# A change to a kernel

A Trainium2 kernel in raw Bass. Each change is traced through the code before it is run; then its result is given, and at the end why.

## The inputs

From the reference program:

~~~python
kernel_name = 'mk_early_fusion_embed_d1_tok_img4096_r4_28623c'
~~~

The reference program's inputs, by name, type and shape:

~~~text
x: float32 [8, 128, 64, 2]
x_txt: int32 [8, 512]
L0_tok_log_dt: float32 [128]
L0_tok_B: float32 [128, 64, 2]
L0_tok_inv_A_real: float32 [128, 64]
L0_tok_A_imag: float32 [128, 64]
L0_txt_char_codebook: float32 [64, 1024]
L0_attn_weight: float32 [1024, 1024]
L0_attn_mask: int32 [1024, 1024]
L0_ffn_base_packed: int32 [1024, 512]
L0_ffn_scales: float32 [1024, 1]
L0_ffn_w_ortho: float32 [1024, 1024]
~~~

## The kernel

This version passes the check below. Parts that the changes do not touch are left out, as marked.

~~~python
from contextlib import ExitStack
import concourse.bass as bass
from concourse import mybir
ALU = mybir.AluOpType
ACT = mybir.ActivationFunctionType
AX = mybir.AxisListType
F32 = mybir.dt.float32
F16 = mybir.dt.float16
I32 = mybir.dt.int32
P = 128
EPS = 1e-5
DECAY = 0.95
TOP = float(2 ** 15)
ZS = 1024.0
EXPONENT = 0x7F800000
MAGIC = 12582912.0
LOG2E = 1.4426950408889634
LN2_HI, LN2_LO = 0.693359375, -2.12194440e-4
INV_2PI = 0.15915494309189535
PI2_A = 6.28125
PI2_B = round((6.283185307179586 - PI2_A) * 2 ** 21) / 2 ** 21
PI2_C = 6.283185307179586 - PI2_A - PI2_B
PI_DOWN = 3.1415925
RSQRT = 1597463007.0 + 14 * 2.0 ** 23
EXP_POLY = [1 / 5040, 1 / 720, 1 / 120, 1 / 24, 1 / 6, 0.5, 1.0, 1.0]
def fusion_kernel(nc, x, x_txt, log_dt, B, inv_A_real, A_imag, codebook, weight, mask,
                  packed, scales, ortho, out):
    CH, H, N, _ = x.shape
    NB, T = x_txt.shape
    V, D = codebook.shape
    KT = D // P
    HD = D // 2
    TILES = T // P
    CW = 2 * P
    H2 = H // 2
    HG = 8
    GROUPS = H2 // HG
    LOGS = 10
    CONSTS = 12
    LA = 7
    assert D == 1024 and V == 64 and 2 * V == P and N == 64 and H == P
    assert TILES == 4 and CH % 4 == 0 and GROUPS == NB == 8
    with ExitStack() as ctx:
        def sb(name, shape, dt):
            return ctx.enter_context(nc.sbuf_tensor(name, shape, dt))
        def ps(name, shape, dt):
            return ctx.enter_context(nc.psum_tensor(name, shape, dt))
        def sem(name):
            return ctx.enter_context(nc.semaphore(name))
        w1 = [sb(f"w1_{n}", [P, KT, D], F16) for n in ("hi", "lo")]
        w2 = [sb(f"w2_{n}", [P, KT, D], F16) for n in ("hi", "lo")]
# ... lines 52 to 55 left out
        hrow = [sb(f"hrow{n}", [P, D], F32) for n in range(TILES)]
# ... lines 57 to 59 left out
        z_rows = [z_parts[:, n, :] for n in range(2)]
# ... lines 61 to 89 left out
        norm = sb("norm", [P, H2], F32)
        bn = [sb(f"bn{n}", [P, 2, 6], F32) for n in range(2)]
        mv = [sb(f"mv{n}", [P, 2], F32) for n in range(2)]
        ln = [sb(f"ln{n}", [P, 8], F32) for n in range(2)]
        U = sb("U", [P, HG, 2, P], F32)
        Ut = sb("Ut", [P, HG, 2, P // 2], F32)
        Y = sb("Y", [P, HG, 2, KT, CH], F32)
        Yb = sb("Yb", [P, HG, 2, 2, KT * CH], F32)
        C = sb("C", [P, CH, 2, H2], F32)
# ... lines 99 to 102 left out
        psT = ps("psT", [P, 2, HD], F32)
# ... lines 104 to 107 left out
        def w2_nat(r):
            return hrow[2 + r][:, :] if r < 2 else w1_nat[:, r - 2, :]
# ... lines 110 to 112 left out
        w2hi_i = w2[0][:, :, :].rearrange("p a b -> p (a b)").bitcast(I32)
        w2lo_i = w2[1][:, :, :].rearrange("p a b -> p (a b)").bitcast(I32)
        MB = 3
# ... lines 116 to 124 left out
        NT = LOGS * H2
        uf = U[:, :, :, :].rearrange("p a b c -> p (a b c)")
        yf = Yb[:, :, :, :, :].rearrange("p a b c d -> p (a b c d)")
        tmp = [uf[:, n * NT:(n + 1) * NT] for n in range(3)] + [yf[:, n * NT:(n + 1) * NT] for n in range(3)]
# ... lines 129 to 144 left out
        nibbles, w2_built, w2_squared = (sem(n) for n in ("nibbles", "w2_built", "w2_squared"))
# ... lines 146 to 155 left out
        hhi_ready, hrow_ready, z_ready, zhi_ready, zlo_ready = (
            sem(n) for n in ("hhi_ready", "hrow_ready", "z_ready", "zhi_ready", "zlo_ready"))
        h_turned, z_turned = [sem("h_turned0"), sem("h_turned1")], sem("z_turned")
        turn_allowed = sem("turn_allowed")
        ln_step = [sem("ln1_step"), sem("ln2_step")]
        std_ready = [sem("std1_ready"), sem("std2_ready")]
        LNS, LN_VAR, LN_OUT = 8, 3, 8
        pool_step = sem("pool_step")
        base_ready, norm_ready, sines = sem("base_ready"), sem("norm_ready"), sem("sines")
        uy_ready, kmm_done, tok_ready, kmax_ready, tok_scaled = (
            sem(n) for n in ("uy_ready", "kmm_done", "tok_ready", "kmax_ready", "tok_scaled"))
        def after(eng, s, count):
            if not isinstance(count, int) or count > 0:
                eng.wait_ge(s, count)
        NBT = NB + CH // TILES
        def text_batch(g):
            return not isinstance(g, int) or g < NB
        def makes(g, j):
            if not isinstance(g, int):
                return "text"
            q = 2 * g + j // 2 + 1
            return "text" if q < 2 * NB else "token" if q < 2 * NBT else None
        def group_of(g, j):
            if isinstance(g, int) and g >= NB - 1:
                return NB - 1 if (g, j) == (NB - 1, 1) else None
            return g if j == 3 else None
        def whole(eng, tile):
            for j in range(TILES):
                tile(0, j)
            with eng.Fori(1, NB - 1) as g:
                for j in range(TILES):
                    tile(g, j)
            for g in range(NB - 1, NBT):
                for j in range(TILES):
                    tile(g, j)
        def columns(par, d):
            return s32[par][:, d if par == 0 else d % 4, :]
        def turn_bank(l, m):
            return (psT if m % 4 < 2 else (psB, psA)[l])[:, m % 2, :]
        block = ctx.enter_context(nc.Block())
        @block.sync
        def _(sp):
            def load_idx(g, par):
                if isinstance(g, int):
                    row = x_txt[g:g + 1, 0:CW] if par == 0 else x_txt[g:g + 1, CW - 2:T]
                else:
                    row = x_txt[bass.ds(g, 1), 0:CW] if par == 0 else x_txt[bass.ds(g, 1), CW - 2:T]
                sp.dma_start(idx[par][:, :], row.broadcast_to([P, row.shape[1]])).then_inc(ld_idx[par], 16)
            def turn_h(par, half):
                part = slice(4 * half, 4 * half + 4)
                for rows, cols in zip(h_rows, (s_hi[par], s_lo[par])):
                    sp.dma_start_transpose(out=rows[:, part, :, :].rearrange("p a b c -> p (a b) c"),
                                           in_=cols[:, part, :].rearrange("p a b -> p (a b)"))\
                        .then_inc(h_turned[half], 16)
            def turn_z(i, z_cols):
                sp.wait_ge(zlo_ready, i + 1)
                sp.sem_inc(turn_allowed, 1)
                if z_cols is not z_last:
                    after(sp, l2_done, 2 * i)
                    sp.sem_inc(turn_allowed, 1)
                for cols, rows in zip(z_cols, z_rows):
                    sp.dma_start_transpose(out=cols[:, :, :], in_=rows).then_inc(z_turned, 16)
            for half in range(2):
                sp.dma_start(cb_nat[half * V:(half + 1) * V, :], codebook).then_inc(ld_cb, 16)
            load_idx(0, 0)
            load_idx(0, 1)
# ... lines 222 to 235 left out
            for r in range(KT):
                after(sp, mask_summed, r - MB + 1)
                sp.dma_start(mk[r % MB], mask[r * P:(r + 1) * P, :]).then_inc(ld_mk[r % MB], 16)
                sp.dma_start(w1_nat[:, r, :], weight[r * P:(r + 1) * P, :]).then_inc(ld_w[r], 16)
            sp.dma_start(w2hi_i.rearrange("p (r k) -> p r k", r=KT), packed.rearrange("(r p) k -> p r k", p=P)).then_inc(ld_pk, 16)
            def load_ortho(r):
                sp.dma_start(w2_nat(r), ortho[r * P:(r + 1) * P, :]).then_inc(ld_or[r], 16)
            for r in range(2):
                load_ortho(r)
            for half in range(2):
                sp.wait_ge(lo_ready, 4 * half + 4)
                turn_h(0, half)
            for r in range(2, KT):
                if r in (2, 6):
                    sp.wait_ge(w_turned[0], KT if r == 2 else 2 * KT)
                load_ortho(r)
            def text_out(g, j):
                rows = slice(H + j * P, H + (j + 1) * P)
                return out[g, rows, :] if isinstance(g, int) else \
                    out[bass.ds(g, 1), rows, :].rearrange("a p d -> (a p) d")
            def store(g, j):
                i = TILES * g + j
                sp.wait_ge(out_ready, 2 * i + 2)
                dst = out[TILES * (g - NB) + j, 0:H, :] if isinstance(g, int) and g >= NB else text_out(g, j)
                sp.dma_start(dst, hrow[j][:, :]).then_inc(stored[j], 16)
            def tile(g, j):
                i, q = TILES * g + j, 2 * g + j // 2
                if not (isinstance(g, int) and g == 0 and j == 0):
                    turn_z(i - 1, (z_hi, z_lo))
                if j % 2 == 0 and (not isinstance(g, int) or g < NB - 1):
                    sp.wait_ge(hot_ready, 2 * g + j // 2 + 1)
                    load_idx(g + 1, j // 2)
                if j >= 2:
                    store(g, j - 2)
                elif not isinstance(g, int) or g > 0:
                    store(g - 1, j + 2)
                if j % 2 == 1 and makes(g, j) is not None:
                    sp.wait_ge(hrow_ready, i + 1)
                    for half in range(2):
                        sp.wait_ge(lo_ready, KT * (q + 1) + 4 * half + 4)
                        sp.sem_inc(turn_allowed, 1)
                        turn_h((j // 2 + 1) % 2, half)
# ... lines 278 to 284 left out
        def _(pe):
            def lay_row(n, col, bank):
                pe.wait_ge(col_ready, n)
                pe.matmul(bank[0:1, 0, 0:P], col, ident[:, :], start=True, stop=True).then_inc(row_laid, 1)
            def spread_top(n, bank):
                pe.wait_ge(top_ready, n)
                pe.matmul(bank[:, 1, 0:1], ones[0:1, :], one_max[0:1, 0:1], start=True, stop=True)\
                    .then_inc(top_spread, 1)
            def gather(q, d, par):
                n = KT * q + d
                if d == 0:
                    pe.wait_ge(hot_ready, q + 1)
                after(pe, prod_ready, n)
                pe.matmul(psG[:, 0, 0:CW], cb[:, 1 + d * P:1 + (d + 1) * P], hot[par][:, 1:CW + 1],
                          start=True, stop=True)
                pe.matmul(psG[:, 0, CW:2 * CW], cb[:, d * P:(d + 1) * P], hot[par][:, 0:CW],
                          start=True, stop=True).then_inc(c12_done, 1)
                after(pe, enc_ready, n)
                pe.matmul(psG[:, 1, 0:CW], cb[:, 2 + d * P:2 + (d + 1) * P], hot[par][:, 2:CW + 2],
                          start=True, stop=True).then_inc(c0_done, 1)
            def product1(j, h, k):
                off = (j % 2) * P
                hi, lo = s_hi[j // 2][:, k, off:off + P], s_lo[j // 2][:, k, off:off + P]
                wh, wl = (w[:, k, h * HD:(h + 1) * HD] for w in w1)
                pe.matmul(psA[:, h, :], hi, wh, start=(k == 0), stop=False)
                pe.matmul(psA[:, h, :], hi, wl, start=False, stop=False)
                mm = pe.matmul(psA[:, h, :], lo, wh, start=False, stop=(k == KT - 1))
                if k == KT - 1:
                    mm.then_inc(l1_done, 1)
            def layer1(q, i, j, h):
                after(pe, h1_ready, 2 * (i - 1) + h + 1)
                for k in range(KT):
                    if j % 2 == 0 and h == 0:
                        pe.wait_ge(hi_ready, KT * q + k + 1)
                        pe.wait_ge(lo_ready, KT * q + k + 1)
                    product1(j, h, k)
            def product2(h, k, z_cols):
                wh, wl = (w[:, k, h * HD:(h + 1) * HD] for w in w2)
                pe.matmul(psB[:, h, :], z_cols[0][:, k, :], wh, start=(k == 0), stop=False)
                pe.matmul(psB[:, h, :], z_cols[0][:, k, :], wl, start=False, stop=False)
                mm = pe.matmul(psB[:, h, :], z_cols[1][:, k, :], wh, start=False, stop=(k == KT - 1))
                if k == KT - 1:
                    mm.then_inc(l2_done, 1)
            def layer2(i, h, z_cols):
                after(pe, out_ready, 2 * (i - 1) + h + 1)
                if h == 0:
                    pe.wait_ge(z_turned, 32 * (i + 1))
                for k in range(KT):
                    product2(h, k, z_cols)
            def token_group(g):
                pe.wait_ge(uy_ready, g + 1)
                for u in range(HG):
                    for ri in range(2):
                        mm = pe.matmul(psT[:, u // 4, (u % 4) * P:(u % 4 + 1) * P], U[:, u, ri, :],
                                       Yb[:, u, ri, :, :].rearrange("p a b -> p (a b)"),
                                       start=(ri == 0), stop=(ri == 1))
                    if u % 4 == 3:
                        mm.then_inc(kmm_done, 1)
            def turn_weights(l, nat, before, product):
                for m in range(2 * KT + 3):
                    if m < 2 * KT:
                        half, k = m // KT, m % KT
                        before(m)
                        after(pe, w_lo[l], m - 3)
                        for u in range(4):
                            mm = pe.transpose(turn_bank(l, m)[:, u * P:(u + 1) * P],
                                              nat(half * 4 + u)[:, k * P:(k + 1) * P], ident[:, :])
                        mm.then_inc(w_turned[l], 1)
                    if m >= 3:
                        pe.wait_ge(w_lo[l], m - 2)
                        product((m - 3) // KT, (m - 3) % KT)
            pe.wait_ge(consts, CONSTS)
            lay_row(1, cs[:, 0:1], psA)
            spread_top(1, psA)
            pe.wait_ge(sig_ready, 1)
            for j in range(TILES):
# ... lines 361 to 366 left out
            for n in range(2):
                pe.transpose(psT[:, 0, n * H2:(n + 1) * H2], ai_nat[:, n * P:(n + 1) * P], small)
            for n in range(2):
                mm = pe.transpose(psT[:, 0, (2 + n) * H2:(3 + n) * H2],
                                  b_nat[:, 0:2 * P].rearrange("p (m r) -> p m r", r=2)[:, :, n], small)
            mm.then_inc(tok_turned, 1)
            for half in range(2):
                for m in range(CH):
                    c, ri = half * (CH // 2) + m // 2, m % 2
# ... lines 376 to 380 left out
            for r in range(KT):
                pe.wait_ge(mask_summed, r + 1)
                if r < 2:
                    pe.wait_ge(tok_taken, 2)
                after(pe, mask_read, r - 1)
                pe.matmul(psT[:, r % 2, 0:32], blocks[:, :], mred[:, r % 2, :], start=True, stop=True)\
                    .then_inc(mask_spread, 1)
                if r < KT - 1:
                    gather(0, r + 1, 0)
            lay_row(2, ws[0][:, 0:1], psA)
            spread_top(2, psA)
            pe.wait_ge(centred, KT)
            pe.wait_ge(mask_read, KT)
            pe.wait_ge(tok_taken, 3)
            pe.wait_ge(sig_read, 1)
            pe.wait_ge(lo_ready, KT)
            turn_weights(0, lambda r: w1_nat[:, r, :], lambda m: None, lambda h, k: product1(0, h, k))
            def before_w2(m):
                if m % KT == 0:
                    pe.wait_ge(w2_built, 4 * (m // KT) + 4)
                if m == 2:
                    pe.wait_ge(h1_ready, 4)
            def tile(g, j):
                i, q, kind = TILES * g + j, 2 * g + j // 2, makes(g, j)
                def slot(s):
                    if kind == "text":
                        gather(q + 1, 4 * (j % 2) + s, (j // 2 + 1) % 2)
                first, w2_turns = (isinstance(g, int) and (g, j) == (0, n) for n in range(2))
                second = not (first or w2_turns)
                slot(0)
                if first:
                    layer1(0, 1, 1, 0)
                elif second:
                    layer1(q, i, j, 0)
                if w2_turns:
                    lay_row(3, ws[1][:, 0:1], psT)
                slot(1)
                if first:
                    layer1(0, 1, 1, 1)
                elif second:
                    layer1(q, i, j, 1)
                if w2_turns:
                    spread_top(3, psT)
                    pe.wait_ge(w_scaled[1], 1)
                    pe.wait_ge(z_turned, 32)
                    turn_weights(1, w2_nat, before_w2, lambda h, k: product2(h, k, (z_hi, z_lo)))
                slot(2)
                if second:
                    layer2(i - 1, 0, (z_hi, z_lo))
                group = group_of(g, j)
                if group is not None:
                    token_group(group)
                slot(3)
                if second:
                    layer2(i - 1, 1, (z_hi, z_lo))
                if group is not None:
                    pe.wait_ge(tok_ready, 2 * group + 2)
                if isinstance(g, int) and (g, j) == (NB - 1, 1):
                    lay_row(4, ks[:, 0:1], psT)
                    spread_top(4, psT)
                    pe.wait_ge(tok_scaled, 1)
            whole(pe, tile)
            last = TILES * NBT - 1
            layer2(last, 0, z_last)
            layer2(last, 1, z_last)
        @block.scalar
        def _(act):
            def gathered(n):
                act.wait_ge(c12_done, n + 1)
                after(act, prod_ready, n)
                act.activation(c1s[:, :], psG[:, 0, 0:CW], ACT.Identity, scale=cs[:, 8:9]).then_inc(c1_ready, 1)
            def high(n, par, d, made, m):
                act.wait_ge(made, m + 1)
                act.activation(s_hi[par][:, d, :], columns(par, d), ACT.Copy).then_inc(hi_ready, 1)
            def ortho_square(r):
                act.wait_ge(ld_or[r], 16)
                after(act, w2_squared, r)
                act.activation(junk, w2_nat(r), ACT.Square, accum_out=squares[:, 1, r:r + 1])\
                    .then_inc(w2_squared, 1)
            PREPARE = {0: (2, 3), 1: (4, 5), 2: (6, 7)}
            def weights_high_part(l, w, m):
                half, k = m // KT, m % KT
                act.wait_ge(w_turned[l], m + 1)
                act.activation(w[0][:, k, half * HD:(half + 1) * HD], turn_bank(l, m), ACT.Identity,
                               scale=ws[l][:, 1:2]).then_inc(w_hi[l], 1)
            def rows_high(g, q, j, i, col):
                for half in range(2):
                    act.wait_ge(h_turned[half], 32 * (q + 1))
                after(act, stored[j], 16 * g)
                act.activation(hrow[j].rearrange("p (a b) -> p a b", a=KT), h_rows[0][:, :, j % 2, :], ACT.Identity,
                               scale=rowscale[:, col:col + 1]).then_inc(hhi_ready, 1)
            def std(l, i):
                act.wait_ge(ln_step[l], LNS * i + LN_VAR)
                act.activation(ln[l][:, 5:6], mv[l][:, 1:2], ACT.Sqrt, bias=eps[:, :])\
                    .then_inc(std_ready[l], 1)
            act.wait_ge(cb_scaled, 1)
            act.activation(cb[:, 2:D + 2], cb_nat[:, :], ACT.Identity, scale=cs[:, 3:4]).then_inc(cb_hi, 1)
            act.activation(cb[:, 0:2], cb_nat[:, D - 2:D], ACT.Identity, scale=cs[:, 3:4]).then_inc(cb_hi, 1)
            act.wait_ge(tok_turned, 1)
            act.activation(ein[:, 1, :], psT[:, 0, 0:H2], ACT.Copy)
            act.activation(prm[:, :, :].rearrange("p a b -> p (a b)"), psT[:, 0, H2:4 * H2], ACT.Copy)\
                .then_inc(tok_taken, 1)
            for half in range(2):
                act.wait_ge(tok_turned, 2 + half)
                act.activation(C[:, half * 4:(half + 1) * 4, :, :].rearrange("p a b c -> p (a b c)"),
                               (psT if half == 0 else psB)[:, 1, :], ACT.Copy).then_inc(tok_taken, 1)
            gathered(0)
            for r in range(KT):
# ... lines 489 to 495 left out
                act.wait_ge(w1_squared, r + 1)
                act.activation(w1_nat[:, r, :], w1_nat[:, r, :], ACT.Identity, bias=nmean[:, r:r + 1])\
                    .then_inc(centred, 1)
            for r in range(2):
                ortho_square(r)
            act.wait_ge(w_scaled[0], 1)
            for m in range(2 * KT):
                if m == 5:
                    rows_high(0, 0, 0, 0, 0)
                elif m == 11:
                    std(0, 0)
                weights_high_part(0, w1, m)
            def tile(g, j):
                i, q, kind = TILES * g + j, 2 * g + j // 2, makes(g, j)
                text, par = text_batch(g), (j // 2 + 1) % 2
                col = j if text else TILES
                def slot_in(s):
                    d = 4 * (j % 2) + s
                    if kind == "text":
                        gathered(KT * (q + 1) + d)
                    elif kind == "token":
                        c = 2 * (q + 1 - 2 * NB)
                        act.wait_ge(tok_scaled, 1)
                        act.wait_ge(l1_done, 2 * i)
                        act.wait_ge(lo_ready, KT * (q + 1) + d - 3)
                        act.activation(columns(par, d), tok[:, d, c:c + 2, :].rearrange("p a b -> p (a b)"),
                                       ACT.Identity, scale=ks[:, 1:2]).then_inc(tok_copied, 1)
                def slot_out(s):
                    d = 4 * (j % 2) + s
                    if kind == "text":
                        high(KT * (q + 1) + d, par, d, scanned, KT * (q + 1) + d)
                    elif kind == "token":
                        high(KT * (q + 1) + d, par, d, tok_copied, KT * (q + 1 - 2 * NB) + d)
                def prepare(s):
                    if isinstance(g, int) and g == 0 and j == 0:
                        for r in PREPARE.get(s, ()):
                            ortho_square(r)
                slot_in(0)
                if not (isinstance(g, int) and g == 0 and j == 0):
                    rows_high(g, q, j, i, col)
                slot_out(0)
                if not (isinstance(g, int) and g == 0 and j == 0):
                    std(0, i)
                prepare(0)
                slot_in(1)
                slot_out(1)
                prepare(1)
                if isinstance(g, int) and g == 0 and j == 1:
                    act.wait_ge(base_ready, 1)
                    act.activation(tmp[3], tmp[0], ACT.Sin)
                    act.activation(tmp[4], tmp[0], ACT.Sin, scale=0.5).then_inc(sines, 1)
                if isinstance(g, int) and g == 0 and j == 1:
                    act.wait_ge(w_scaled[1], 1)
                    for m in range(2 * KT):
                        weights_high_part(1, w2, m)
                slot_in(2)
                std(1, i)
                slot_out(2)
                prepare(2)
                act.wait_ge(ln_step[1], LNS * i + LN_OUT)
                after(act, zlo_ready, i)
                act.activation(z[:, :], hrow[j][:, :], ACT.Identity, bias=ln[1][:, 4:5],
                               scale=ln[1][:, 3:4]).then_inc(z_ready, 1)
                after(act, z_turned, 32 * i)
                act.wait_ge(z_ready, i + 1)
                act.activation(z_rows[0], z[:, :], ACT.Copy, scale=ZS).then_inc(zhi_ready, 1)
                slot_in(3)
                slot_out(3)
                prepare(3)
                group = group_of(g, j)
                if group is not None:
                    for b in range(2):
                        act.wait_ge(kmm_done, 2 * group + b + 1)
                        first = HG * group + 4 * b
                        act.activation(
                            tok_heads[:, :, :, bass.ds(first, 4)].rearrange("p m a u -> p u a m"),
                            psT[:, b, :].rearrange("p (u a m) -> p u a m", u=4, a=2), ACT.Copy)\
                            .then_inc(tok_ready, 1)
            whole(act, tile)
        @block.vector
        def _(dve):
            steps = [0]
            def link(ins):
                steps[0] += 1
                ins.then_inc(dstep, 1)
                dve.wait_ge(dstep, steps[0])
            def power_of_two(out, in_):
                link(dve.tensor_scalar(out.bitcast(I32), in_.bitcast(I32), EXPONENT, None, ALU.bitwise_and))
            def spread_max(n, bank):
                dve.wait_ge(row_laid, n)
                dve.tensor_reduce(one_max[0:1, 0:1], bank[0:1, 0, 0:P], AX.X, ALU.max).then_inc(top_ready, 1)
                dve.wait_ge(top_spread, n)
            def weight_scale(l):
                w = ws[l]
                spread_max(2 + l, (psA, psT)[l])
                link(dve.tensor_scalar(w[:, 3:4], (psA, psT)[l][:, 1, 0:1], 1e-30, None, ALU.max))
                link(dve.tensor_scalar(w[:, 4:5].bitcast(I32), w[:, 3:4].bitcast(I32), 1, None,
                                       ALU.logical_shift_right))
                link(dve.tensor_scalar(w[:, 5:6].bitcast(I32), w[:, 4:5].bitcast(I32), -1.0, RSQRT,
                                       ALU.mult, ALU.add))
                dve.tensor_scalar(w[:, 1:2].bitcast(I32), w[:, 5:6].bitcast(I32), EXPONENT, None,
                                  ALU.bitwise_and).then_inc(w_scaled[l], 1)
                dve.wait_ge(w_scaled[l], 1)
                link(dve.reciprocal(w[:, 2:3], w[:, 1:2]))
                if l == 1:
                    link(dve.tensor_scalar(w[:, 7:8], w[:, 2:3], 1.0 / ZS, None, ALU.mult))
            def weights_low(l, w, between):
                for m in range(2 * KT):
                    half, k = m // KT, m % KT
                    between(m)
                    dve.wait_ge(w_hi[l], m + 1)
                    part = slice(half * HD, (half + 1) * HD)
                    dve.scalar_tensor_tensor(out=w[1][:, k, part], in0=turn_bank(l, m), scalar=ws[l][:, 1:2],
                                             in1=w[0][:, k, part], op0=ALU.mult, op1=ALU.subtract)\
                        .then_inc(w_lo[l], 1)
            def one_hot(q, par):
                cols = CW if par == 0 else CW + 2
                loaded = 16 * (q // 2 + 1) if isinstance(q, int) else 16 * batch_of[0]
                dve.wait_ge(ld_idx[par], loaded)
                after(dve, c0_done, KT * (q - 1))
                dve.tensor_scalar(hot[par][:, CW + 2 - cols:CW + 2], idx[par][:, :], pidf[:, 0:1], None,
                                  ALU.is_equal).then_inc(hot_ready, 1)
# ... lines 618 to 634 left out
            def low(n, par, d):
                dve.wait_ge(hi_ready, n + 1)
                dve.tensor_tensor(s_lo[par][:, d, :], columns(par, d), s_hi[par][:, d, :], ALU.subtract)\
                    .then_inc(lo_ready, 1)
# ... lines 639 to 670 left out
            link(dve.tensor_scalar(rowscale[:, 0:TILES], psB[:, 0, :].rearrange("p (j t) -> p j t", j=TILES)[:, :, 0],
                                   cs[:, 7:8], None, ALU.mult))
            dve.reciprocal(rowscale[:, 0:TILES], rowscale[:, 0:TILES]).then_inc(sig_read, 1)
            for r in range(KT):
                dve.wait_ge(ld_mk[r % MB], 16 * (r // MB + 1))
                after(dve, mask_spread, r - 1)
                dve.tensor_reduce(mred[:, r % 2, :], mk[r % MB].rearrange("p (b w) -> p b w", w=32), AX.X,
                                  ALU.add).then_inc(mask_summed, 1)
                encode(0, r, 0, None)
                dve.wait_ge(mask_spread, r + 1)
                after(dve, masked, r - 1)
                dve.tensor_scalar(bmask[:, r % 2, :], psT[:, r % 2, 0:32], 0.0, None, ALU.is_gt)\
                    .then_inc(mask_read, 1)
                dve.wait_ge(mask_read, r + 1)
# ... lines 685 to 695 left out
            dve.tensor_reduce(ws[0][:, 0:1], squares[:, 0, :], AX.X, ALU.max).then_inc(col_ready, 1)
            weight_scale(0)
            dve.wait_ge(sig_read, 1)
            link(dve.tensor_scalar(rowcoef[:, 0:TILES], rowscale[:, 0:TILES], ws[0][:, 2:3], None, ALU.mult))
            def build(r):
                dve.wait_ge(w2_squared, r + 1)
                pair = w2_nat(r).rearrange("p (m b) -> p m b", b=2)
                for b, nib in enumerate((w2lo_i, w2hi_i)):
                    ins = dve.scalar_tensor_tensor(out=pair[:, :, b], in0=nib[:, r * HD:(r + 1) * HD],
                                                   scalar=sc28[:, r:r + 1], in1=pair[:, :, b],
                                                   op0=ALU.mult, op1=ALU.add)
                ins.then_inc(w2_built, 1)
            BUILD = {(0, 0): (0, 1), (0, 1): (2, 3), (0, 2): (4, 5), (0, 3): (6, 7)}
            def normalise(l, i, scale_col):
                w, s, base = ln[l], ln_step[l], LNS * i
                dve.wait_ge(std_ready[l], i + 1)
                if l == 1:
                    after(dve, z_ready, i)
                dve.reciprocal(w[:, 1:2], w[:, 5:6]).then_inc(s, 1)
                dve.wait_ge(s, base + 5)
                dve.scalar_tensor_tensor(out=w[:, 2:3], in0=w[:, 1:2], scalar=w[:, 1:2], in1=w[:, 0:1],
                                         op0=ALU.mult, op1=ALU.mult).then_inc(s, 1)
                dve.wait_ge(s, base + 6)
                dve.scalar_tensor_tensor(out=w[:, 3:4], in0=w[:, 2:3], scalar=1.5, in1=w[:, 1:2],
                                         op0=ALU.add, op1=ALU.mult).then_inc(s, 1)
                dve.wait_ge(s, base + 7)
                if l == 0:
                    dve.tensor_tensor(w[:, 4:5], w[:, 3:4], scale_col, ALU.mult).then_inc(s, 1)
                else:
                    dve.scalar_tensor_tensor(out=w[:, 4:5], in0=w[:, 3:4], scalar=-1.0, in1=mv[1][:, 0:1],
                                             op0=ALU.mult, op1=ALU.mult).then_inc(s, 1)
            def statistics(l, i, j):
                s, base = ln_step[l], LNS * i
                for h in range(2):
                    if l == 0:
                        dve.wait_ge(hrow_ready, i + 1)
                    else:
                        dve.wait_ge(h1_ready, 2 * i + h + 1)
                    dve.bn_stats(bn[l][:, h, :], hrow[j][:, h * HD:(h + 1) * HD]).then_inc(s, 1)
                dve.wait_ge(s, base + 2)
                dve.memset(ln[l][:, 6:7], 0.0)
                dve.bn_aggr(mv[l][:, :], bn[l][:, :, :].rearrange("p a b -> p (a b)")).then_inc(s, 1)
                dve.wait_ge(s, base + 3)
                dve.tensor_scalar(ln[l][:, 0:1], mv[l][:, 1:2], EPS, -0.5, ALU.add, ALU.mult).then_inc(s, 1)
            def finish(i, j, h):
                dve.wait_ge(l2_done, 2 * i + h + 1)
                part = hrow[j][:, h * HD:(h + 1) * HD]
                dve.scalar_tensor_tensor(out=part, in0=psB[:, h, :], scalar=ws[1][:, 7:8], in1=part,
                                         op0=ALU.mult, op1=ALU.add).then_inc(out_ready, 1)
            def z_low(i):
                dve.wait_ge(zhi_ready, i + 1)
                dve.scalar_tensor_tensor(out=z_rows[1], in0=z[:, :], scalar=ZS, in1=z_rows[0],
                                         op0=ALU.mult, op1=ALU.subtract).then_inc(zlo_ready, 1)
            def rows_low(j, i, col):
                dve.wait_ge(hhi_ready, i + 1)
                rows = hrow[j].rearrange("p (a b) -> p a b", a=KT)
                dve.scalar_tensor_tensor(out=rows, in0=h_rows[1][:, :, j % 2, :], scalar=rowscale[:, col:col + 1],
                                         in1=rows, op0=ALU.mult, op1=ALU.add).then_inc(hrow_ready, 1)
            def residual(i, j, h):
                if h == 0:
                    dve.wait_ge(ln_step[0], LNS * i + LN_OUT)
                dve.wait_ge(l1_done, 2 * i + h + 1)
                part = hrow[j][:, h * HD:(h + 1) * HD]
                dve.scalar_tensor_tensor(out=part, in0=psA[:, h, :], scalar=ln[0][:, 4:5], in1=part,
                                         op0=ALU.mult, op1=ALU.add).then_inc(h1_ready, 1)
            def between(m):
                if m == 3:
                    one_hot(1, 1)
                    dve.wait_ge(ld_sc, 16)
                    dve.tensor_scalar(sc28[:, :], sc[:, :], 2.0 ** -28, None, ALU.mult).then_inc(nibbles, 1)
                elif m == 5:
                    dve.wait_ge(ld_pk, 16)
                    dve.tensor_scalar(w2hi_i, w2hi_i, 0x88, None, ALU.bitwise_xor).then_inc(nibbles, 1)
                elif m == 7:
                    rows_low(0, 0, 0)
                elif m == 9:
                    statistics(0, 0, 0)
                elif m == 11:
                    dve.wait_ge(nibbles, 2)
                    dve.tensor_scalar(w2lo_i, w2hi_i, 28, None, ALU.logical_shift_left).then_inc(nibbles, 1)
                elif m == 13:
                    normalise(0, 0, rowcoef[:, 0:1])
                    residual(0, 0, 0)
            weights_low(0, w1, between)
            dve.wait_ge(nibbles, 3)
            dve.tensor_scalar(w2hi_i, w2hi_i, 4, 28, ALU.logical_shift_right, ALU.logical_shift_left)\
                .then_inc(nibbles, 1)
            dve.wait_ge(nibbles, 4)
            def tile(g, j):
                i, q, kind = TILES * g + j, 2 * g + j // 2, makes(g, j)
                text, par = text_batch(g), (j // 2 + 1) % 2
                first = isinstance(g, int) and g == 0
                batch_of[0] = g + 2
                def slot_in(s):
                    if kind == "text":
                        encode(q + 1, 4 * (j % 2) + s, par, i)
                def slot_out(s):
                    if kind is not None:
                        low(KT * (q + 1) + 4 * (j % 2) + s, par, 4 * (j % 2) + s)
                def build_some(s):
                    if first:
                        for r in BUILD.get((j, s), ()):
                            build(r)
                if not first or j >= 2:
                    finish(i - 2, (j + 2) % 4, 1)
                slot_in(0)
                col = j if text else TILES
                if not first or j > 0:
                    rows_low(j, i, col)
                    statistics(0, i, j)
                slot_out(0)
                build_some(0)
                if not first or j > 0:
                    normalise(0, i, rowcoef[:, col:col + 1])
                if first and j == 1:
                    dve.wait_ge(w2_squared, KT)
                    link(dve.tensor_scalar(sq8[:, :], sc[:, :], 8.0, None, ALU.mult))
                    link(dve.tensor_tensor(sq8[:, :], sq8[:, :], sq8[:, :], ALU.mult))
                    link(dve.tensor_tensor(sq8[:, :], sq8[:, :], squares[:, 1, :], ALU.add))
                    dve.tensor_reduce(ws[1][:, 0:1], sq8[:, :], AX.X, ALU.max).then_inc(col_ready, 1)
                if not first or j > 0:
                    residual(i, j, 0)
                slot_in(1)
                slot_out(1)
                build_some(1)
                if first and j == 1:
                    dve.wait_ge(base_ready, 1)
                    dve.reciprocal(norm[:, :], norm[:, :]).then_inc(norm_ready, 1)
                residual(i, j, 1)
                statistics(1, i, j)
                if first and j == 1:
                    weight_scale(1)
                    weights_low(1, w2, lambda m: None)
                slot_in(2)
                normalise(1, i, None)
                slot_out(2)
                build_some(2)
                if j % 2 == 1 and (not isinstance(g, int) or q + 2 < 2 * NB):
                    one_hot(q + 2, j // 2)
                if not first or j >= 1:
                    finish(i - 1, (j + 3) % 4, 0)
                z_low(i)
                slot_in(3)
                slot_out(3)
                build_some(3)
                group = group_of(g, j)
                if group is not None:
                    dve.wait_ge(tok_ready, 2 * group + 2)
                    dve.tensor_reduce(kmax[:, bass.ds(group, 1)], tok_heads[:, :, :, bass.ds(HG * group, HG)],
                                      AX.XYZ, ALU.max, apply_absolute_value=True).then_inc(kmax_ready, 1)
                if isinstance(g, int) and (g, j) == (NB - 1, 1):
                    dve.wait_ge(kmax_ready, GROUPS)
                    dve.tensor_reduce(ks[:, 0:1], kmax[:, :], AX.X, ALU.max).then_inc(col_ready, 1)
                    spread_max(4, psT)
                    link(dve.tensor_scalar(ks[:, 2:3], psT[:, 1, 0:1], 1e-30, None, ALU.max))
                    link(dve.reciprocal(ks[:, 3:4], ks[:, 2:3]))
                    link(dve.tensor_scalar(ks[:, 3:4], ks[:, 3:4], TOP, None, ALU.mult))
                    power_of_two(ks[:, 1:2], ks[:, 3:4])
                    link(dve.reciprocal(rowscale[:, TILES:TILES + 1], ks[:, 1:2]))
                    dve.tensor_tensor(rowcoef[:, TILES:TILES + 1], rowscale[:, TILES:TILES + 1], ws[0][:, 2:3],
                                      ALU.mult).then_inc(tok_scaled, 1)
            whole(dve, tile)
            last = TILES * NBT - 1
            finish(last - 1, 2, 1)
            finish(last, 3, 0)
            finish(last, 3, 1)
        @block.gpsimd
        def _(pool):
            made = [0]
            def const(ins):
                made[0] += 1
                ins.then_inc(consts, 1)
                pool.wait_ge(consts, made[0])
# ... lines 869 to 874 left out
            const(pool.memset(eps[:, :], EPS))
            for half in range(2):
                const(pool.iota(pid[half * V:(half + 1) * V, :], pattern=[[0, 1]], base=0, channel_multiplier=1))
            const(pool.tensor_copy(pidf[:, :], pid[:, :]))
            const(pool.memset(blocks[:, :], 1.0))
# ... lines 880 to 887 left out
            def link(ins):
                count[0] = count[0] + 1
                ins.then_inc(pool_step, 1)
                pool.wait_ge(pool_step, count[0])
            def ts(out, in_, s1, op0, s2=None, op1=ALU.bypass):
                link(pool.tensor_scalar(out, in_, s1, s2, op0, op1) if s2 is not None
                     else pool.tensor_scalar(out, in_, s1, None, op0))
            def tt(out, a, b, op):
                link(pool.tensor_tensor(out, a, b, op))
# ... lines 897 to 930 left out
            tt(tmp[1][:, 0:H2], ai, ai, ALU.mult)
            pool.tensor_tensor(norm[:, :], norm[:, :], tmp[1][:, 0:H2], ALU.add).then_inc(base_ready, 1)
            pool.wait_ge(sines, 1)
            zr, zi = (zp[:, n, :, :].rearrange("p a b -> p (a b)") for n in range(2))
            tt(tmp[4], tmp[4], tmp[4], ALU.mult)
# ... lines 936 to 948 left out
            tt(fi, t0, t1, ALU.add)
            pool.wait_ge(norm_ready, 1)
            tt(fr, fr, norm[:, :], ALU.mult)
            tt(fi, fi, norm[:, :], ALU.mult)
# ... lines 953 to 975 left out
            GSTEPS = 4 + 4 * LA + 4 * (LOGS - LA) + 1
            def group(g):
                at = [0]
                def signal(ins):
                    at[0] += 1
                    ins.then_inc(pool_step, 1)
                def step(ins):
                    signal(ins)
                    pool.wait_ge(pool_step, done + GSTEPS * g + at[0])
# ... lines 985 to 991 left out
                def double(t, src, dst, scratch, l, w, conj):
                    shape = [P, HG, 2, w]
                    zr_, zi_ = (zg[:, n, l, :].unsqueeze(2).unsqueeze(3).to_broadcast(shape) for n in range(2))
                    step(pool.tensor_tensor(dst, src, zr_, ALU.mult))
                    step(pool.tensor_tensor(scratch, src, zi_, ALU.mult))
                    step(pool.tensor_tensor(dst[:, :, 0, :], dst[:, :, 0, :], scratch[:, :, 1, :],
                                            ALU.add if conj else ALU.subtract))
                    step(pool.tensor_tensor(dst[:, :, 1, :], dst[:, :, 1, :], scratch[:, :, 0, :],
                                            ALU.subtract if conj else ALU.add))
# ... lines 1001 to 1014 left out
_INS = ["x", "x_txt", "L0_tok_log_dt", "L0_tok_B", "L0_tok_inv_A_real", "L0_tok_A_imag", "L0_txt_char_codebook",
        "L0_attn_weight", "L0_attn_mask", "L0_ffn_base_packed", "L0_ffn_scales", "L0_ffn_w_ortho"]
def kernel(**inputs):
# ... lines 1018 to 1023 left out
    for name in _INS:
        a = _np.ascontiguousarray(inputs[name])
        arrays[f"in_{name}"] = a
        args.append(nc.dram_tensor(f"in_{name}", a.shape, _mybir.dt.from_np(a.dtype), kind="ExternalInput").ap())
    heads, times, features = inputs["x"].shape[1], inputs["x_txt"].shape[1], inputs["L0_attn_weight"].shape[0]
    shape = (inputs["x"].shape[0], heads + times, features)
    args.append(nc.dram_tensor("out", shape, _mybir.dt.float32, kind="ExternalOutput").ap())
# ... lines 1031 to 1034 left out
~~~

## The check

Each version is built for the chip and then run in the instruction-level simulator with its race detector on. The run must end, and the outputs must be finite and agree with the reference within bounds. A version can fail by a data race, a semaphore race, a deadlock, NaN or inf, wrong values, a read of memory that it has not written, or a refusal by the build. The simulator fills memory that was never written with NaN and refuses most reads of bytes that still belong to an earlier tile.

## Change 1, to the kernel above

~~~diff
--- before.py
+++ after.py
@@ -333,6 +333,7 @@
                     product2(h, k, z_cols)
             def token_group(g):
                 pe.wait_ge(uy_ready, g + 1)
+                after(pe, tok_ready, 2 * g)
                 for u in range(HG):
                     for ri in range(2):
                         mm = pe.matmul(psT[:, u // 4, (u % 4) * P:(u % 4 + 1) * P], U[:, u, ri, :],
@@ -414,13 +415,13 @@
                     layer1(q, i, j, 0)
                 if w2_turns:
                     lay_row(3, ws[1][:, 0:1], psT)
+                    spread_top(3, psT)
                 slot(1)
                 if first:
                     layer1(0, 1, 1, 1)
                 elif second:
                     layer1(q, i, j, 1)
                 if w2_turns:
-                    spread_top(3, psT)
                     pe.wait_ge(w_scaled[1], 1)
                     pe.wait_ge(z_turned, 32)
                     turn_weights(1, w2_nat, before_w2, lambda h, k: product2(h, k, (z_hi, z_lo)))
@@ -428,13 +429,11 @@
                 if second:
                     layer2(i - 1, 0, (z_hi, z_lo))
                 group = group_of(g, j)
-                if group is not None:
-                    token_group(group)
                 slot(3)
                 if second:
                     layer2(i - 1, 1, (z_hi, z_lo))
                 if group is not None:
-                    pe.wait_ge(tok_ready, 2 * group + 2)
+                    token_group(group)
                 if isinstance(g, int) and (g, j) == (NB - 1, 1):
                     lay_row(4, ks[:, 0:1], psT)
                     spread_top(4, psT)
@@ -457,10 +456,12 @@
                 after(act, w2_squared, r)
                 act.activation(junk, w2_nat(r), ACT.Square, accum_out=squares[:, 1, r:r + 1])\
                     .then_inc(w2_squared, 1)
-            PREPARE = {0: (2, 3), 1: (4, 5), 2: (6, 7)}
+            PREPARE = {1: (4, 5), 3: (6, 7)}
             def weights_high_part(l, w, m):
                 half, k = m // KT, m % KT
                 act.wait_ge(w_turned[l], m + 1)
+                if l == 1 and 4 <= k and half == 0:
+                    act.wait_ge(w2_built, k + 1)
                 act.activation(w[0][:, k, half * HD:(half + 1) * HD], turn_bank(l, m), ACT.Identity,
                                scale=ws[l][:, 1:2]).then_inc(w_hi[l], 1)
             def rows_high(g, q, j, i, col):
@@ -505,6 +506,8 @@
                 elif m == 11:
                     std(0, 0)
                 weights_high_part(0, w1, m)
+            for r in range(2, 4):
+                ortho_square(r)
             def tile(g, j):
                 i, q, kind = TILES * g + j, 2 * g + j // 2, makes(g, j)
                 text, par = text_batch(g), (j // 2 + 1) % 2
@@ -526,39 +529,43 @@
                         high(KT * (q + 1) + d, par, d, scanned, KT * (q + 1) + d)
                     elif kind == "token":
                         high(KT * (q + 1) + d, par, d, tok_copied, KT * (q + 1 - 2 * NB) + d)
+                def normalised():
+                    act.wait_ge(ln_step[1], LNS * i + LN_OUT)
+                    after(act, zlo_ready, i)
+                    act.activation(z[:, :], hrow[j][:, :], ACT.Identity, bias=ln[1][:, 4:5],
+                                   scale=ln[1][:, 3:4]).then_inc(z_ready, 1)
+                    after(act, z_turned, 32 * i)
+                    act.wait_ge(z_ready, i + 1)
+                    act.activation(z_rows[0], z[:, :], ACT.Copy, scale=ZS).then_inc(zhi_ready, 1)
                 def prepare(s):
                     if isinstance(g, int) and g == 0 and j == 0:
                         for r in PREPARE.get(s, ()):
                             ortho_square(r)
                 slot_in(0)
-                if not (isinstance(g, int) and g == 0 and j == 0):
+                tile00 = isinstance(g, int) and (g, j) == (0, 0)
+                if not tile00:
                     rows_high(g, q, j, i, col)
                 slot_out(0)
-                if not (isinstance(g, int) and g == 0 and j == 0):
-                    std(0, i)
-                prepare(0)
+                std(1 if tile00 else 0, i)
                 slot_in(1)
                 slot_out(1)
                 prepare(1)
                 if isinstance(g, int) and g == 0 and j == 1:
-                    act.wait_ge(base_ready, 1)
-                    act.activation(tmp[3], tmp[0], ACT.Sin)
-                    act.activation(tmp[4], tmp[0], ACT.Sin, scale=0.5).then_inc(sines, 1)
-                if isinstance(g, int) and g == 0 and j == 1:
                     act.wait_ge(w_scaled[1], 1)
                     for m in range(2 * KT):
                         weights_high_part(1, w2, m)
+                        if m == 12:
+                            act.wait_ge(base_ready, 1)
+                            act.activation(tmp[3], tmp[0], ACT.Sin)
+                            act.activation(tmp[4], tmp[0], ACT.Sin, scale=0.5).then_inc(sines, 1)
+                if tile00:
+                    normalised()
                 slot_in(2)
-                std(1, i)
+                if not tile00:
+                    std(1, i)
                 slot_out(2)
-                prepare(2)
-                act.wait_ge(ln_step[1], LNS * i + LN_OUT)
-                after(act, zlo_ready, i)
-                act.activation(z[:, :], hrow[j][:, :], ACT.Identity, bias=ln[1][:, 4:5],
-                               scale=ln[1][:, 3:4]).then_inc(z_ready, 1)
-                after(act, z_turned, 32 * i)
-                act.wait_ge(z_ready, i + 1)
-                act.activation(z_rows[0], z[:, :], ACT.Copy, scale=ZS).then_inc(zhi_ready, 1)
+                if not tile00:
+                    normalised()
                 slot_in(3)
                 slot_out(3)
                 prepare(3)
@@ -705,7 +712,6 @@
                                                    scalar=sc28[:, r:r + 1], in1=pair[:, :, b],
                                                    op0=ALU.mult, op1=ALU.add)
                 ins.then_inc(w2_built, 1)
-            BUILD = {(0, 0): (0, 1), (0, 1): (2, 3), (0, 2): (4, 5), (0, 3): (6, 7)}
             def normalise(l, i, scale_col):
                 w, s, base = ln[l], ln_step[l], LNS * i
                 dve.wait_ge(std_ready[l], i + 1)
@@ -770,13 +776,20 @@
                     rows_low(0, 0, 0)
                 elif m == 9:
                     statistics(0, 0, 0)
-                elif m == 11:
-                    dve.wait_ge(nibbles, 2)
-                    dve.tensor_scalar(w2lo_i, w2hi_i, 28, None, ALU.logical_shift_left).then_inc(nibbles, 1)
                 elif m == 13:
                     normalise(0, 0, rowcoef[:, 0:1])
                     residual(0, 0, 0)
+            def between_w2(m):
+                if 1 <= m <= 4:
+                    build(3 + m)
+                elif m == 12:
+                    dve.wait_ge(base_ready, 1)
+                    dve.reciprocal(norm[:, :], norm[:, :]).then_inc(norm_ready, 1)
             weights_low(0, w1, between)
+            residual(0, 0, 1)
+            statistics(1, 0, 0)
+            dve.wait_ge(nibbles, 2)
+            dve.tensor_scalar(w2lo_i, w2hi_i, 28, None, ALU.logical_shift_left).then_inc(nibbles, 1)
             dve.wait_ge(nibbles, 3)
             dve.tensor_scalar(w2hi_i, w2hi_i, 4, 28, ALU.logical_shift_right, ALU.logical_shift_left)\
                 .then_inc(nibbles, 1)
@@ -792,52 +805,53 @@
                 def slot_out(s):
                     if kind is not None:
                         low(KT * (q + 1) + 4 * (j % 2) + s, par, 4 * (j % 2) + s)
-                def build_some(s):
-                    if first:
-                        for r in BUILD.get((j, s), ()):
-                            build(r)
+                def build_one(r):
+                    if isinstance(g, int) and (g, j) == (0, 0):
+                        build(r)
                 if not first or j >= 2:
                     finish(i - 2, (j + 2) % 4, 1)
                 slot_in(0)
+                if first and j == 1:
+                    weight_scale(1)
                 col = j if text else TILES
                 if not first or j > 0:
                     rows_low(j, i, col)
                     statistics(0, i, j)
                 slot_out(0)
-                build_some(0)
+                build_one(0)
                 if not first or j > 0:
                     normalise(0, i, rowcoef[:, col:col + 1])
+                if not first or j > 0:
+                    residual(i, j, 0)
+                slot_in(1)
+                slot_out(1)
+                if not first or j > 0:
+                    residual(i, j, 1)
+                    statistics(1, i, j)
+                else:
+                    normalise(1, i, None)
+                    build(1)
                 if first and j == 1:
+                    weights_low(1, w2, between_w2)
+                slot_in(2)
+                if not first or j > 0:
+                    normalise(1, i, None)
+                slot_out(2)
+                if j % 2 == 1 and (not isinstance(g, int) or q + 2 < 2 * NB):
+                    one_hot(q + 2, j // 2)
+                if not first or j >= 1:
+                    finish(i - 1, (j + 3) % 4, 0)
+                z_low(i)
+                build_one(2)
+                slot_in(3)
+                slot_out(3)
+                if first and j == 0:
+                    build(3)
                     dve.wait_ge(w2_squared, KT)
                     link(dve.tensor_scalar(sq8[:, :], sc[:, :], 8.0, None, ALU.mult))
                     link(dve.tensor_tensor(sq8[:, :], sq8[:, :], sq8[:, :], ALU.mult))
                     link(dve.tensor_tensor(sq8[:, :], sq8[:, :], squares[:, 1, :], ALU.add))
                     dve.tensor_reduce(ws[1][:, 0:1], sq8[:, :], AX.X, ALU.max).then_inc(col_ready, 1)
-                if not first or j > 0:
-                    residual(i, j, 0)
-                slot_in(1)
-                slot_out(1)
-                build_some(1)
-                if first and j == 1:
-                    dve.wait_ge(base_ready, 1)
-                    dve.reciprocal(norm[:, :], norm[:, :]).then_inc(norm_ready, 1)
-                residual(i, j, 1)
-                statistics(1, i, j)
-                if first and j == 1:
-                    weight_scale(1)
-                    weights_low(1, w2, lambda m: None)
-                slot_in(2)
-                normalise(1, i, None)
-                slot_out(2)
-                build_some(2)
-                if j % 2 == 1 and (not isinstance(g, int) or q + 2 < 2 * NB):
-                    one_hot(q + 2, j // 2)
-                if not first or j >= 1:
-                    finish(i - 1, (j + 3) % 4, 0)
-                z_low(i)
-                slot_in(3)
-                slot_out(3)
-                build_some(3)
                 group = group_of(g, j)
                 if group is not None:
                     dve.wait_ge(tok_ready, 2 * group + 2)
~~~

### Trace

1. Hunks in order.
 - PE `token_group`: adds `after(pe, tok_ready, 2 * g)`, guarding both banks of psT.
 - PE tile: `spread_top(3, psT)` moves before slot(1). `token_group` moves after slot(3) and layer2, and the trailing wait `tok_ready >= 2*group+2` goes.
 - ACT: PREPARE becomes {1:(4,5), 3:(6,7)}; squares 2,3 come before the tiles. `weights_high_part` gains a wait on w2_built for l=1, half 0, k>=4.
 - ACT tile: std(1,0) and the z writes of tile (0,0) come earlier; the sines move inside the w2 loop after m=12.
 - DVE: BUILD goes; builds 0..3 sit in tile (0,0), builds 4..7 in `between_w2`. residual(0,0,1), statistics(1,0,0) and the w2lo_i shift follow `weights_low(0)`. The reciprocal of norm moves to m=12, sq8 to the end of tile (0,0), weight_scale(1) to the start of tile (0,1).

2. Does psT get overwritten by a later token group before ACT has copied it? Group 0 is issued at (0,3) with a count of 0, so no wait is emitted. Earlier readers of psT are the w2 turns. PE at m=18 waited `w_lo[1] >= 16`, and each w_lo follows a w_hi, so both readers are done. In the Fori, group g waits tok_ready 2g: group 1 waits 2, group 4 waits 8, and group 7 at (7,1) waits 14. Each earlier group gives exactly two increments, one per bank, so the guard covers both copies.

3. With the trailing wait removed, what protects psT at `lay_row(4, ks[:, 0:1], psT)`? It waits col_ready 4. The DVE gives that after `kmax_ready >= GROUPS`, and its eighth kmax follows `tok_ready >= 16`. All copies are therefore complete. The U and Yb matmuls still signal kmm_done, and ACT waits it. No gather or layer waits on the delayed token group, and layer2(i-1,1) before it needs only out_ready from the finish at the start of the DVE tile. No cycle appears.

4. Tile (0,1), the scale handshake. PE runs gather n=12, then lay_row(3) waits col_ready 3. The increments are cs, ws[0], ws[1]; the third is now at the end of DVE tile (0,0). PE then waits top_ready 3. The DVE in tile (0,1) has only encode of n=12 before `weight_scale(1)`. That needs PE's c12/c0 for n=12, issued before lay_row, and ACT's gathered(12), first in its tile. encode is partly left out; nothing printed makes it need a later gather. spread_max waits row_laid 3, reduces psT bank 0, PE writes bank 1, and the DVE reads it. PE turns into psT only after `w_scaled[1]`, whose increment follows the linked read of bank 1.

5. Is ws[1][:, 0:1] ready in tile (0,0)? The DVE waits `w2_squared >= KT`. ACT order is 0,1 before weights, 2,3 after them, 4,5 at prepare(1), 6,7 at prepare(3): sequential, as `after(act, w2_squared, r)` demands. SP loads ortho rows 2..7 on w_turned[0] 8 and 16, before its tile loop. ACT reaches prepare(3) after high(11), which needs only slot 3 of the DVE, earlier than this wait. No cycle.

6. residual(0,0,1) waits l1_done 2. PE's `turn_weights(0, ...)` runs products for m=3..18, both halves of tile 0, and the last needs w_lo[0] 16, already given by the DVE. h1_ready becomes 2. statistics(1,0,0) waits hrow_ready 1, or rather h1_ready 1 and 2 since l is 1, and gives ln_step[1] 1..4. In tile (0,0) the j=0 branch skips both, so neither is doubled.

7. std(1,0) waits ln_step[1] 3 and gives std_ready[1] 1. normalise(1,0) comes after slot_out(1) and brings the count to 8. ACT `normalised()` waits 8 before slot_in(2); the DVE reaches that count without gathered(10). Afterwards encode n=10 waits for ACT, which has already passed. z is written after hrow[0] is final, ordered by h1_ready through statistics. z_low still waits zhi_ready 1.

8. Nibbles: sc28 gives 1, xor gives 2, the w2lo_i shift waits 2 and gives 3, the w2hi_i shift waits 3 and gives 4, then wait 4. All this precedes build(0). The shift is only later than before.

9. Do w2 writes destroy nibbles not yet used? Row r of the int32 view is 512*4 = 2048 bytes, the same bytes as w2[.][:, r, :] (1024*2). k=0..3 are written after PE's wait w2_built 4. The builds run 0 after slot_out(0), 1, then 2 after z_low, 3: in order, with w2_squared up to 4 already given. For k=4 ACT waits w2_built 5, and for k=7 waits 8. The DVE's builds 4..7 run in `between_w2` at m=1..4.

10. The DVE's low write of w2[1][:, k, :] for k>=4 waits w_hi k+1, which ACT gives after w2_built k+1, so even the same-engine write after read is ordered by semaphores. Half 1 follows PE's wait w2_built 8 at m=8.

11. Could that deadlock? DVE build(4) needs w_hi 1, and build(7) needs w_hi 4. ACT gives w_hi 1..4 without the new wait. PE transposes up to m=3 need w_lo 0. At m=2 PE waits h1_ready 4: residual(1,1,0) and (1,1,1) now both precede `weights_low(1)`, on l1_done 3 and 4 from PE tile (0,0). PE slot(1) needs only ACT and DVE slots before them. At m=8 PE needs w2_built 8 and w_lo 5; the DVE has done build(7) before w_lo 5.

12. Sines and norm: ACT waits base_ready after m=12; the DVE waits it before w_hi 13. base_ready comes from the Pool, whose printed wait after it is `sines`. Both waits come later than before, so nothing previously ahead of the Pool is now behind it. The Pool uses tmp[4] after sines and norm after norm_ready.

13. Statistics reuse: bn_aggr for i=1 rewrites mv[1] after the DVE saw std_ready[1] 1. normalise(1,1) waits z_ready 1 before rewriting ln[1] columns 1..4. ACT std(1,1) runs after its w2 loop, while statistics(1,1) is done before it.

14. `junk` is in lines left out. The squares of 6,7 now land in it after z is written, so an alias with z would matter. In the earlier version z was written with no wait on w2_squared 8 although the squares carefully wait on one another; that suggests separate bytes but does not prove it.

15. Forecast: no fault is found in printed lines. The riskiest new access is build(4..7) reading nibbles while w2 is being filled, closed by `act.wait_ge(w2_built, k + 1)`. The handshake of step 4 and the unseen junk alias remain the residual doubt. The version is expected to pass.

Verdict before the run: it passes the check (chance of passing: 86 in 100).

### Result

The version passed the check.

## Why change 1 passed

A near version failed with a data race:

~~~text
RaceCondition: Single-core race (core 0)
WRITE(w2_hi) without proper synchronization with prior op READ(w2_hi) which is DVE instruction #203, but this WRITE is only synchronized with DVE instructions through #201.
Prior Instruction I-4707 : DVE TensorScalarPtr out=[dt.float32@tok_set+2049:[[8192, 128], [2, 512]]] in=[dt.int32@w2_hi_set+2048:[[4096, 128], [1, 512]], dt.float32@sc28_set+4:[[8, 128], [1, 1]], dt.float32@tok_set+2049:[[8192, 128], [2, 512]]] op0=AluOpType.mult reverse0=False op1=AluOpType.add reverse1=False apply_transpose=False is_tensor_scalar_addr=False is_scalar_tensor_tensor=True is_tensor_tensor_scan=False negate_second_output=False  update:S[w2_built]++1
[cut]
~~~

From that version to this one:

~~~diff
--- before.py
+++ after.py
@@ -461,4 +461,6 @@
                 half, k = m // KT, m % KT
                 act.wait_ge(w_turned[l], m + 1)
+                if l == 1 and 4 <= k and half == 0:
+                    act.wait_ge(w2_built, k + 1)
                 act.activation(w[0][:, k, half * HD:(half + 1) * HD], turn_bank(l, m), ACT.Identity,
                                scale=ws[l][:, 1:2]).then_inc(w_hi[l], 1)
@@ -779,6 +781,6 @@
                     residual(0, 0, 0)
             def between_w2(m):
-                if m in (1, 3, 5, 7):
-                    build(4 + m // 2)
+                if 1 <= m <= 4:
+                    build(3 + m)
                 elif m == 12:
                     dve.wait_ge(base_ready, 1)
~~~

The riskiest place is the first pass of `weights_low(1, w2, between_w2)`. Builds 4 to 7 still read packed nibbles through `w2hi_i` while ACT fills `w[0][:, k, ...]`. Row r of the int32 view takes 512 × 4 = 2048 bytes, exactly the bytes of `w2[0][:, r, :]` (1024 × 2).

The near version's message fits build(4). Its operand `w2_hi_set+2048` is element 4 × 512. The output at `tok_set+2049` is the second of build's two instructions. The writer is not named; it is likely ACT's write at m=4.

Without the new wait, ACT at m=4 waits only for `w_turned[1]` 5. PE's transposes for m=4 follow `w_lo[1]` 1, which the DVE gives at m=0, before build(4) at m=1. That fits DVE #201 as the m=0 low part and #203 as the unordered read.

Here `act.wait_ge(w2_built, k + 1)` demands 5, 6, 7 and 8 for k=4 to 7. DVE low writes inherit this through `w_hi`, and half 1 follows PE's `w2_built` 8. Moving build(5) to build(7) to m=2 to 4 supplies the counts sooner, but build(4) stays at m=1, so the move alone would leave the reported pair unordered (not run). The deciding rule, that a semaphore must order another engine's write after the read, comes from the message and the code.

On a chip. No chip run of this version is shown, and a pass in the simulator leaves that open.

The trace in hindsight. Steps 9 to 11 decided it: the shared 2048-byte rows, the waits of 5 to 8, and no cycle, since build(7) needs only `w_hi` 4 and precedes `w_lo` 5. The near run shows that the first of these risks was real. Step 4 leaned on the partly left-out `encode`, and step 14 on the place of `junk`, whose lines are left out, where it argued from the older order and rightly called that no proof. The pass settles both for the checker only.

To carry over. When work that reads a packed buffer is moved into the loop that overwrites it under another view, compute each row's bytes in both views, and check that the writing engine waits, directly or through another engine's waits, on a semaphore given by the read itself or by a later compute instruction of the reader, not by an earlier instruction of the reader.
